# A change to a kernel

A Trainium2 kernel in raw Bass. Each change is traced through the code before it is run; then its result is given, and at the end why.

## The inputs

The reference program's inputs, by name, type and shape:

~~~text
L0_attn_x: float32 [16, 512, 256]
L0_attn_w_qkv: float32 [256, 3072]
L0_attn_w_out: float32 [1024, 256]
L0_attn_q_scale: float32 [64]
L0_attn_k_scale: float32 [64]
L0_ffn_weight_int8: int8 [256, 256]
L0_ffn_weight_scale: float32 [256, 1]
L0_ffn_bias: float32 [256]
L1_attn_wq: float32 [256, 16, 64]
L1_attn_bq: float32 [16, 64]
L1_attn_wk: float32 [256, 16, 64]
L1_attn_bk: float32 [16, 64]
L1_attn_wv: float32 [256, 16, 64]
L1_attn_bv: float32 [16, 64]
L1_attn_wo: float32 [16, 64, 256]
L1_attn_bo: float32 [256]
L1_ffn_fast_b: float32 [16, 16]
L1_ffn_w_fc: float32 [1024, 256]
L1_ffn_w_proj: float32 [256, 1024]
L1_ffn_u: float32 [1024, 16]
L1_ffn_v: float32 [16, 256]
L1_ffn_gate: float32 []
~~~

## The kernel

This version passes the check below. Parts that the changes do not touch are left out, as marked.

~~~python
import itertools
import math
from contextlib import ExitStack
import numpy as np
import concourse.bass as bass
from concourse import mybir
from concourse.alu_op_type import AluOpType as ALU
F32 = mybir.dt.float32
F32R = mybir.dt.float32r
BF16 = mybir.dt.bfloat16
INT8, INT32 = (mybir.dt.int8, mybir.dt.int32)
ACT = mybir.ActivationFunctionType
AX = mybir.AxisListType
P = 128
B, S, DIM = (16, 512, 256)
# ... lines 16 to 20 left out
WS = 128
NW = S // WS
# ... lines 23 to 87 left out
def run_attention(nc, io, mem, psum):
    SC, TP, PJ, QK = (psum['sc'], psum['tp'], psum['pj'], psum['qk'])
    def spare(i):
        pair, w = divmod(i, NW)
        return w == 3 and pair % PAIRS not in (0, 6)
    def tp_bank(h, i):
        return TP if h == 0 else QK if spare(i) else SC[0][0]
    g = semaphores(nc, 'att', 'x_in', 'x_keep', 'xt_pe', 'xh_act', 'xl_dve', 'pj_pe', 'sq_act', 'rot_dve',
        'rot_pool', 'raw_dve', 'ss_dve', 'rl_act', 'rn_act', 'kn_pool', 'qt_pe', 'qt_dve', 'kt_pe', 'kt_act',
        'sc_pe', 'sm_dve', 'e_act', 'rc_dve', 'exn_pool', 't_pe', 'pt_act', 'pt_dve', 'pv_pe', 'ot_act', 'op_pe',
# ... lines 98 to 104 left out
    def span(w):
        lo, hi = (max(0, w - 1), min(NW - 1, w + 1))
# ... lines 107 to 121 left out
    class Half:
        def __init__(self, b, p, u, first, last):
            self.b, self.p, self.u, self.first, self.last = (b, p, u, first, last)
            self.pair = PAIRS * b + p
            self.window, self.w = (NW * self.pair + 2 * u, 2 * u)
            self.next_window, self.next_w = (self.window + 2, 2 - 2 * u)
# ... lines 128 to 180 left out
    def rotary(t, j):
        return mem['rot'][:, t, 2 * j:2 * j + 2, :].unsqueeze(2).to_broadcast([P, 2, 2, DH])
    w1_in = [nc.alloc_semaphore(f'att_w1_in{k}') for k in range(2)]
    W1_FIRST, W1_COUNT = (8, 2 * DC * 2)
    w1_hi, w1_lo = (mem[k][:, :, :, :].rearrange('p w c n -> p (w c n)') for k in ('w1_hi', 'w1_lo'))
    w1_raw = [flat(mem['xin'])[:, k * 512:(k + 1) * 512] for k in range(2)]
    def w1_columns(k):
        return slice(k * 512, (k + 1) * 512)
    def w1_piece(at):
        k = 2 * at.p + at.u - W1_FIRST
        return k if at.last and 0 <= k < W1_COUNT else None
    def x_bank(seq, k):
        return TP if (seq, k) == (0, 1) else QK
    def pe_x(e, seq, k):
        if seq:
            e.wait_ge(g['x_in'], 16 * seq)
        else:
            e.wait_ge(x_first[k], 16)
        if (seq, k) == (0, 0):
            e.wait_ge(g['ident_in'], 16)
        for c in range(DC):
            for t in range(2):
                col = (2 * c + t) * P
                last = e.transpose(x_bank(seq, k)[:, col:col + P], mem['xin'][:, 2 * k + t, c * P:(c + 1) * P],
                    ident[:, :])
        last.then_inc(g['xt_pe'], 1)
    def pe_project(e, seq, m, p, t, c):
        if p == 0 and t % 2 == 0 and c == 0:
            e.wait_ge(g['xl_dve'], 2 * seq + 1 + t // 2)
        if c == 0 and due(TT * m + t - 1):
            e.wait_ge(g['rot_dve'], TT * m + t - 1)
        if (seq, t, c) == (0, 0, 0):
            piece = [p in pairs for pairs in PIECES].index(True)
            e.wait_ge(g['wl_pool'], piece + 1)
            e.wait_ge(g['wl_dve'], piece + 1)
        for k, (a, w) in enumerate(((xhi, whi), (xhi, wlo), (xlo, whi))):
            last = e.matmul(PJ[t % 2][:, 0:3 * PW], a[:, c, t * P:(t + 1) * P],
                w[:, c, p * 3 * PW:(p + 1) * 3 * PW], start=c == 0 and k == 0, stop=c == DC - 1 and k == 2,
                skip_group_check=True)
        if c == DC - 1:
            last.then_inc(g['pj_pe'], 1)
    def pe_q_transpose(e, n, m, par):
        e.wait_ge(g['rot_pool'], TT * m + TT)
        if due(n):
            e.wait_ge(g['ot_act'], n)
        for t in range(TT):
            last = e.transpose(QK[:, t * P:(t + 1) * P], qr[par][:, t, 0:PW], ident[:, :])
        last.then_inc(g['qt_pe'], 1)
    def pe_k_transpose(e, m, par):
        e.wait_ge(g['qt_dve'], m + 1)
        e.wait_ge(g['kn_pool'], m + 1)
        for t in range(TT):
            last = e.transpose(QK[:, t * P:(t + 1) * P], qr[par][:, t, PW:2 * PW], ident[:, :])
        last.then_inc(g['kt_pe'], 1)
    def pe_scores(e, i, m, par, w):
        if w == 0:
            e.wait_ge(g['kt_act'], m + 1)
        for j in range(2):
            lo, hi, width = span(w + j)
            if due(2 * (i + j - 1)):
                e.wait_ge(g['sm_dve'], 2 * (i + j - 1))
            if j == 0 and due(i - 2):
                e.wait_ge(g['pt_dve'], i - 2)
            for h in range(2):
                e.matmul(SC[j][h][:, 0:width], qT[par][rows(h), (w + j) * WS:(w + j + 1) * WS],
                    kT[par][rows(h), lo * WS:(hi + 1) * WS], start=True, stop=True).then_inc(g['sc_pe'], 1)
    def pe_transpose_weights(e, i, w, h, follows):
        lo, hi, width = span(w)
        e.wait_ge(g['exn_pool'], 2 * i + h + 1)
        if due(i) and not (h and spare(i)):
            e.wait_ge(g['pt_dve' if h else 'pt_act'], i)
        if h and spare(i):
            seq, p = divmod(i // NW, PAIRS)
            if due(i // NW):
                e.wait_ge(g['ot_act'], i // NW)
            if p == 5 and seq + 1 < B:
                e.wait_ge(g['xl_dve'], 2 * (seq + 1) + 1)
        elif h and w % 2 == 0 and follows:
            e.wait_ge(g['sm_dve'], 2 * (i + 2) + 1)
        for k in range(hi - lo + 1):
# ... lines 261 to 270 stand in the diff
        last.then_inc(g['pv_pe'], 1)
    def pe_out_project(e, seq, k):
        if k:
            e.wait_ge(g['op_dve'], 2 * seq + 1)
        elif seq == 0:
            e.wait_ge(g['wo_in'], 16)
        for t in range(2):
            for c in range(HC):
                last = e.matmul(QK[:, t * DIM:(t + 1) * DIM], ot[:, c, (2 * k + t) * P:(2 * k + t + 1) * P],
                    wo[:, c, :], start=c == 0, stop=c == HC - 1)
        last.then_inc(g['op_pe'], 1)
    def pe_half(e, at):
        n, p, u, i, w = (at.pair, at.p, at.u, at.window, at.w)
        seq, pair = (at.b + (p + 2) // PAIRS, (p + 2) % PAIRS)
        if u == 0 and at.has_pair(-1):
            if p == 1 and not at.first:
                e.wait_ge(g['op_dve'], 2 * at.b)
            if p == 6 and not at.last:
                e.wait_ge(g['xl_dve'], 2 * (at.b + 1) + 1)
            pe_values(e, n - 1, (p - 1) % PAIRS)
        if at.has_next():
            pe_scores(e, at.next_window, n + u, at.next_par, at.next_w)
        if at.at(0, 1) and not at.first:
            pe_out_project(e, at.b - 1, 0)
        if not at.last:
            if at.at(5, 1):
                pe_x(e, at.b + 1, 0)
            if at.at(6, 1):
                pe_x(e, at.b + 1, 1)
        if u == 0:
            if at.has_pair(1):
                pe_q_transpose(e, n, n + 1, (p + 1) % 2)
            pe_transpose_weights(e, i, w, 0, at.has_next())
            if at.has_pair(2):
                pe_project(e, seq, n + 2, pair, w, 0)
                pe_project(e, seq, n + 2, pair, w, 1)
            pe_transpose_weights(e, i, w, 1, at.has_next())
            if at.has_pair(1):
                pe_k_transpose(e, n + 1, (p + 1) % 2)
            pe_transpose_weights(e, i + 1, w + 1, 0, at.has_next())
            pe_transpose_weights(e, i + 1, w + 1, 1, at.has_next())
            if at.has_pair(2):
                pe_project(e, seq, n + 2, pair, w + 1, 0)
                pe_project(e, seq, n + 2, pair, w + 1, 1)
        elif at.at(6, 1):
            pe_transpose_weights(e, i, w, 0, at.has_next())
            pe_transpose_weights(e, i, w, 1, at.has_next())
            pe_transpose_weights(e, i + 1, w + 1, 0, at.has_next())
            if at.has_pair(2):
                pe_project(e, seq, n + 2, pair, w, 0)
                pe_project(e, seq, n + 2, pair, w, 1)
            pe_transpose_weights(e, i + 1, w + 1, 1, at.has_next())
            if at.has_pair(2):
                pe_project(e, seq, n + 2, pair, w + 1, 0)
                pe_project(e, seq, n + 2, pair, w + 1, 1)
        else:
            pe_transpose_weights(e, i, w, 0, at.has_next())
            if at.has_pair(2):
                pe_project(e, seq, n + 2, pair, w, 0)
                pe_project(e, seq, n + 2, pair, w, 1)
            pe_transpose_weights(e, i, w, 1, at.has_next())
            if at.at(0, 1) and not at.first:
                pe_out_project(e, at.b - 1, 1)
            pe_transpose_weights(e, i + 1, w + 1, 0, at.has_next())
            if at.has_pair(2) and p == 0:
                pe_project(e, seq, n + 2, pair, w + 1, 0)
            pe_transpose_weights(e, i + 1, w + 1, 1, at.has_next())
            if at.has_pair(2) and p:
                pe_project(e, seq, n + 2, pair, w + 1, 0)
            if at.has_pair(2):
                pe_project(e, seq, n + 2, pair, w + 1, 1)
    def token_half(t, k):
        return t[:, :, 2 * k * P:(2 * k + 2) * P]
    def act_x(e, seq, k):
        e.wait_ge(g['xt_pe'], 2 * seq + k + 1)
        e.activation(token_half(xhi, k), x_bank(seq, k)[:, :].rearrange('p (c n) -> p c n', c=DC),
            ACT.Copy).then_inc(g['xh_act'], 1)
    def act_project(e, m, p, t):
        e.wait_ge(g['pj_pe'], TT * m + t + 1)
        e.activation(v[p % 4][:, t, :], PJ[t % 2][:, 2 * PW:3 * PW], ACT.Copy)
        e.activation(sq[:, t, :], PJ[t % 2][:, 0:2 * PW], ACT.Square).then_inc(g['sq_act'], 1)
    def act_norms(e, m, par):
# ... lines 353 to 355 left out
        e.activation(rn[:, par, :], rl[:, :], ACT.Exp, scale=-0.5).then_inc(g['rn_act'], 1)
    def act_k_evacuate(e, m, par):
        e.wait_ge(g['kt_pe'], m + 1)
        e.activation(kT[par][:, :], QK[:, :], ACT.Copy).then_inc(g['kt_act'], 1)
# ... lines 360 to 364 left out
    def act_evacuate_weights(e, i, w):
        lo, hi, width = span(w)
        e.wait_ge(g['t_pe'], 2 * i + 1)
        e.activation(pt_window(0, w), blocks(TP, w), ACT.Copy).then_inc(g['pt_act'], 1)
# ... lines 369 to 376 left out
    def act_half(e, at):
        n, p, u, i, w = (at.pair, at.p, at.u, at.window, at.w)
        ahead, next_i, next_w = (at.has_next(), at.next_window, at.next_w)
        if u == 0:
# ... lines 381 to 388 left out
            if ahead:
                act_exp(e, next_i, next_w, 0)
            act_evacuate_weights(e, i, w)
            if ahead:
                act_exp(e, next_i, next_w, 1)
                act_exp(e, next_i + 1, next_w + 1, 0)
# ... lines 395 to 399 left out
            if ahead:
                act_exp(e, next_i + 1, next_w + 1, 1)
        else:
# ... lines 403 to 410 left out
            if ahead:
                act_exp(e, next_i, next_w, 0)
                act_exp(e, next_i, next_w, 1)
                act_exp(e, next_i + 1, next_w + 1, 0)
            act_evacuate_weights(e, i + 1, w + 1)
            if ahead:
                act_exp(e, next_i + 1, next_w + 1, 1)
# ... lines 418 to 421 left out
        if w1_piece(at) is not None:
            act_next_weights(e, w1_piece(at))
    def dve_x(e, seq, k):
        e.wait_ge(g['xh_act'], 2 * seq + k + 1)
        e.tensor_tensor(token_half(xlo, k), x_bank(seq, k)[:, :].rearrange('p (c n) -> p c n', c=DC),
            token_half(xhi, k).bitcast(F32), ALU.subtract).then_inc(g['xl_dve'], 1)
    def dve_rotate(e, m, t):
        e.wait_ge(g['sq_act'], TT * m + t + 1)
        if due(TT * m + t - 1):
            e.wait_ge(g['rot_pool'], TT * m + t - 1)
        heads = 'p (k h d) -> p k h d'
        qk = PJ[t % 2][:, 0:2 * PW].rearrange(heads, k=2, h=2)
        e.tensor_tensor(ra[:, t % 2, :].rearrange(heads, k=2, h=2), qk, rotary(t, 0), ALU.mult)
        last = e.tensor_tensor(rb[:, t % 2, :].rearrange(heads, k=2, h=2), qk, rotary(t, 1), ALU.mult)
        last.then_inc(g['rot_dve'], 1)
    def dve_norms(e, m):
        e.wait_ge(g['sq_act'], TT * m + TT)
        e.tensor_reduce(ss[:, 0, :], sq[:, :, :].rearrange('p t (h d) -> p (t h) d', d=DH), AX.X,
            ALU.add).then_inc(g['raw_dve'], 1)
        e.wait_ge(g['raw_dve'], m + 1)
        e.tensor_scalar(ss[:, 1, :], ss[:, 0, :], NORM_FLOOR ** 2, None, ALU.max).then_inc(g['ss_dve'], 1)
    def dve_q_evacuate(e, m, par):
        e.wait_ge(g['qt_pe'], m + 1)
        e.tensor_copy(qT[par][:, :], QK[:, :]).then_inc(g['qt_dve'], 1)
    def dve_mask_max(e, i, par, w, h):
        lo, hi, width = span(w)
        off = (lo - w + 1) * WS
        e.wait_ge(g['sc_pe'], 2 * i + h + 1)
        if due(2 * i + h - 3):
            e.wait_ge(g['e_act'], 2 * i + h - 3)
        e.tensor_tensor_reduce(out=sm[h][w % 2][:, 0:width], in0=SC[w % 2][h][:, 0:width],
            in1=mem['mask'][:, off:off + width], scale=rn[:, par,
                4 * w + h:4 * w + h + 1], scalar=3e+38, op0=ALU.add,
            op1=ALU.min, accum_out=nm[:, w, h:h + 1]).then_inc(g['sm_dve'], 1)
    def dve_reciprocals(e, i, w):
        e.wait_ge(g['e_act'], 2 * i + 2)
        e.reciprocal(rc[:, w, :], rs[:, w, :]).then_inc(g['rc_dve'], 1)
    def dve_evacuate_weights(e, i, w):
        lo, hi, width = span(w)
        e.wait_ge(g['t_pe'], 2 * i + 2)
        e.tensor_copy(pt_window(1, w), blocks(tp_bank(1, i), w)).then_inc(g['pt_dve'], 1)
    def dve_residual(e, seq, k):
        e.wait_ge(g['op_pe'], 2 * seq + k + 1)
        if k == 0:
            e.wait_ge(g['x_keep'], 16 * (seq + 1))
            if due(seq):
                e.wait_ge(g['y_out'], 16 * seq)
        e.tensor_tensor(halves(mem['res'], k), QK[:, :], halves(mem['xres'], k), ALU.add).then_inc(g['op_dve'], 1)
    def dve_stats(e, seq, k):
        e.wait_ge(g['op_dve'], 2 * seq + k + 1)
        norm.stats(e, seq, mem['res'], (2 * k, 2 * k + 1))
    def dve_amax(e, seq, t):
        if t == 0:
            e.wait_ge(norm.sems['y_act'], seq + 1)
        col = TT * seq + t
        e.tensor_reduce(mem['amax'][:, col:col + 1], mem['res'][:, t, :], AX.X, ALU.max, apply_absolute_value=True)
    def dve_half(e, at):
        n, p, u, i, w = (at.pair, at.p, at.u, at.window, at.w)
        ahead, next_i, next_w, par = (at.has_next(), at.next_window, at.next_w, at.next_par)
        out = at.at(0, 1) and not at.first
        if u == 0 and at.has_pair(1):
            dve_rotate(e, n + 1, 3)
            dve_norms(e, n + 1)
        if u == 1 and at.has_pair(2):
            dve_rotate(e, n + 2, 1)
        if not at.first:
            if at.at(1, 0):
                dve_stats(e, at.b - 1, 1)
        if ahead:
            dve_mask_max(e, next_i, par, next_w, 0)
            dve_mask_max(e, next_i, par, next_w, 1)
        if not at.last:
            if at.at(5, 1):
                dve_x(e, at.b + 1, 0)
            if at.at(6, 1):
                dve_x(e, at.b + 1, 1)
        if u == 0 and at.has_pair(1):
            dve_q_evacuate(e, n + 1, (p + 1) % 2)
        if ahead:
            dve_mask_max(e, next_i + 1, par, next_w + 1, 0)
# ... lines 502 to 516 stand in the diff
            dve_weights_low(e, 3 + p // 2)
        if not at.first:
            for t, step in enumerate(((2, 1), (3, 0), (3, 1), (4, 0))):
                if at.at(*step):
                    dve_amax(e, at.b - 1, t)
    def pool_rotate(e, m, par, t):
        e.wait_ge(g['rot_dve'], TT * m + t + 1)
        half = 'p (h s d) -> p h s d'
        e.tensor_tensor(qr[par][:, t, :].rearrange(half, h=4, s=2), ra[:, t % 2, :].rearrange(half, h=4, s=2),
            rb[:, t % 2, :].rearrange(half, h=4, s=2)[:, :, ::-1, :], ALU.add).then_inc(g['rot_pool'], 1)
    def pool_k_norm(e, m, par):
        e.wait_ge(g['rn_act'], m + 1)
        e.wait_ge(g['rot_pool'], TT * m + TT)
        keys = qr[par][:, :, PW:2 * PW].rearrange('p t (h d) -> p t h d', d=DH)
        factor = rn[:, par, :].rearrange('p (t h) -> p t h', t=TT)[:, :, 2:4]
        e.tensor_tensor(keys, keys, factor.unsqueeze(3).to_broadcast([P, TT, 2, DH]),
            ALU.mult).then_inc(g['kn_pool'], 1)
    def pool_softmax(e, i, w):
        lo, hi, width = span(w)
        e.wait_ge(g['rc_dve'], i + 1)
        for h in range(2):
            row = ex[h][w][:, 0:width]
            e.tensor_scalar(row, row, 0.0, rc[:, w, h:h + 1], ALU.add, ALU.mult).then_inc(g['exn_pool'], 1)
    def pool_next_weights(e, k):
        e.wait_ge(g['w1_act'], k + 1)
        e.tensor_tensor(w1_lo[:, w1_columns(k)], w1_raw[k % 2], w1_hi[:, w1_columns(k)].bitcast(F32),
            ALU.subtract).then_inc(g['w1_pool'], 1)
    def pool_half(e, at):
        n, p, u, i, w = (at.pair, at.p, at.u, at.window, at.w)
        if u == 0 and at.has_pair(1):
            pool_rotate(e, n + 1, (p + 1) % 2, 3)
            pool_k_norm(e, n + 1, (p + 1) % 2)
        if u == 1 and at.has_pair(2):
            pool_rotate(e, n + 2, p % 2, 1)
        if at.has_next():
            pool_softmax(e, at.next_window, at.next_w)
            pool_softmax(e, at.next_window + 1, at.next_w + 1)
        if at.has_pair(2):
            pool_rotate(e, n + 2, p % 2, w)
        if at.at(1, 0) and not at.first:
            norm.rstd(e, at.b - 1)
        if at.first and (at.at(0, 1) or at.at(2, 1)):
            pool_weights_low(e, 3 + p // 2)
        if w1_piece(at) is not None:
            pool_next_weights(e, w1_piece(at))
    x_tiles = io['x'].rearrange('(b t p) d -> b p t d', t=TT, p=P)
    y_tiles = io['y1'].rearrange('(b t p) d -> b p t d', t=TT, p=P)
    with nc.Block() as block:
        @block.sync
        def _(e):
            def load(seq):
                e.wait_ge(g['xt_pe'], 2 * seq)
                e.dma_start(mem['xin'][:, :, :], x_tiles[seq]).then_inc(g['x_in'], 16)
            def keep(seq):
                e.wait_ge(g['op_dve'], 2 * seq)
                e.dma_start(mem['xres'][:, :, :], x_tiles[seq]).then_inc(g['x_keep'], 16)
            def store(seq):
                e.wait_ge(norm.sems['y_act'], seq + 1)
                e.dma_start(y_tiles[seq + 1], mem['res'][:, :, :]).then_inc(g['y_out'], 16)
            for k in range(2):
                e.dma_start(mem['xin'][:, 2 * k:2 * k + 2, :], x_tiles[0][:, 2 * k:2 * k + 2]).then_inc(x_first[k],
                    16)
            for k in range(len(PIECES)):
                dma_piece(e, k, 0)
                if k == 0:
                    e.dma_start(mem['trig'], io['trig'].rearrange('(t p) k d -> p t k d',
                        p=P)).then_inc(g['trig_in'], 16)
            for signal in w_in:
                e.wait_ge(signal, 16 * DC)
            e.dma_start(mem['wo'][:, :, :], io['wo0'].rearrange('(c p) n -> p c n', p=P)).then_inc(g['wo_in'], 16)
            e.dma_start(mem['xres'][:, :, :], x_tiles[0]).then_inc(g['x_keep'], 16)
            load(1)
            for b in range(B - 2):
                load(b + 2)
                keep(b + 1)
                store(b)
            keep(B - 1)
            store(B - 2)
            e.wait_ge(g['xt_pe'], 2 * B)
            raw = io['wqkv1'][:, DC:3 * DC, :].rearrange('p k n -> p (k n)')
# ... lines 597 to 649 left out
        def _(e):
# ... lines 651 to 665 left out
            for w in range(2):
                for h in range(2):
                    dve_mask_max(e, w, 0, w, h)
            for w in range(2):
                dve_reciprocals(e, w, w)
            run_halves(e, dve_half)
            for k in range(2):
                dve_residual(e, B - 1, k)
                dve_stats(e, B - 1, k)
# ... lines 675 to 695 left out
def attention_memory(nc, stack, shared):
    def sb(name, shape, dt=F32):
        return stack.enter_context(nc.sbuf_tensor('a_' + name, shape, dt))
    mem = {k: sb(k, v) for k, v in dict(scales=[P, 2, DH], rot=[P, TT, 4, DH], stage=[P, 3 * HD], wo=[P, HC, DIM],
        ot=[P, PAIRS, S], mask=[P, 3 * WS], half=[P, TT * 4], xin=[P, TT, DIM], xres=[P, TT, DIM], res=[P, TT,
            DIM], ra=[P, 2, 2 * PW], rb=[P, 2, 2 * PW],
        sq=[P, TT, 2 * PW], ss=[P, 2, TT * 4], rl=[P, TT * 4], rn=[P, 2, TT * 4], nm=[P, NW, 2], rs=[P, NW, 2],
        rc=[P, NW, 2], **Norm.buffers('ln1')).items()}
# ... lines 704 to 709 left out
    mem['weights'] = sb('pt', [P, 2 * NW * 3 * WS])
    pt = mem['weights'][:, :].rearrange('p (h k n) -> p h k n', h=2, k=NW)
# ... lines 712 to 722 left out
        'qk': ps('qk')}
def run_layers(nc, io, mem, psum):
# ... lines 725 to 1231 left out
        kv, at, square = (kv_unit(b, c), at_unit(b, c), square_unit(b, c))
# ... lines 1233 to 1330 left out
        e.tensor_scalar(mem['at'], mem['z'], factor, term, ALU.mult, ALU.add).then_inc(g['at_dve'], 1)
# ... lines 1332 to 1371 left out
    def dve_stats(e, norm, added, s, rows, k):
        e.wait_ge(g[added], 2 * s + k + 1)
        norm.stats(e, s, rows, (2 * k, 2 * k + 1))
# ... lines 1375 to 1380 left out
    def dve_last_step(e, c):
# ... lines 1382 to 1390 left out
        if c == 4:
            for k in range(2):
                dve_stats(e, n3, 'y3_pool', s, y3_rows(s), k)
    def dve_step(e, b, c):
        kv, at = (kv_unit(b, c), at_unit(b, c))
# ... lines 1396 to 1410 left out
        if c == 6 and inside(b - 1) and b < B:
            for k in range(2):
                dve_stats(e, n3, 'y3_pool', b - 1, y3_rows(b - 1), k)
# ... lines 1414 to 1427 left out
        if c in (1, 2) and inside(b - 3) and b < B:
            dve_stats(e, n4, 'y4_pool', b - 3, y3_rows(b - 3), c - 1)
        if c in (4, 5) and inside(b + 2):
            dve_stats(e, n2, 's2_pool', b + 2, y2_rows(b + 2), c - 4)
# ... lines 1432 to 1446 left out
        if c == 3 and b >= B:
            for k in range(2):
                dve_stats(e, n4, 'y4_pool', b - 3, y3_rows(b - 3), k)
# ... lines 1450 to 1504 left out
        square, at = (square_unit(b, c), at_unit(b, c))
# ... lines 1506 to 1702 left out
~~~

## The check

Each version is built for the chip and then run in the instruction-level simulator with its race detector on. The run must end, and the outputs must be finite and agree with the reference within bounds. A version can fail by a data race, a semaphore race, a deadlock, NaN or inf, wrong values, a read of memory that it has not written, or a refusal by the build. The simulator fills memory that was never written with NaN and refuses most reads of bytes that still belong to an earlier tile.

## Change 1, to the kernel above

~~~diff
--- before.py
+++ after.py
@@ -261,10 +261,11 @@
             last = e.transpose(tp_bank(h, i)[:, k * P:(k + 1) * P], ex[h][w][:, k * P:(k + 1) * P], ident[:, :])
         last.then_inc(g['t_pe'], 1)
     def pe_values(e, n, p):
-        e.wait_ge(g['pt_act'], NW * n + NW)
-        e.wait_ge(g['pt_dve'], NW * n + NW)
         for k in range(NW):
             lo, hi, width = span(k)
+            if k in (0, 2):
+                e.wait_ge(g['pt_act'], NW * n + NW - 1 + k // 2)
+                e.wait_ge(g['pt_dve'], NW * n + (NW if k or spare(NW * n + NW - 1) else NW - 1))
             for h in range(2):
                 last = e.matmul(QK[rows(h), lo * WS:(hi + 1) * WS], v[p % 4][:, k, rows(h)], pt_keys(h, k),
                     start=k == 0, stop=k == NW - 1, skip_group_check=True)
@@ -502,15 +503,21 @@
         if out:
             dve_residual(e, at.b - 1, 0)
         dve_evacuate_weights(e, i, w)
-        if ahead:
+        if ahead and u == 1 and spare(i + 1):
+            dve_evacuate_weights(e, i + 1, w + 1)
             dve_mask_max(e, next_i + 1, par, next_w + 1, 1)
             dve_reciprocals(e, next_i, next_w)
-        if out:
-            dve_stats(e, at.b - 1, 0)
-            dve_residual(e, at.b - 1, 1)
-        dve_evacuate_weights(e, i + 1, w + 1)
-        if ahead:
             dve_reciprocals(e, next_i + 1, next_w + 1)
+        else:
+            if ahead:
+                dve_mask_max(e, next_i + 1, par, next_w + 1, 1)
+                dve_reciprocals(e, next_i, next_w)
+            if out:
+                dve_stats(e, at.b - 1, 0)
+                dve_residual(e, at.b - 1, 1)
+            dve_evacuate_weights(e, i + 1, w + 1)
+            if ahead:
+                dve_reciprocals(e, next_i + 1, next_w + 1)
         if at.has_pair(2):
             dve_rotate(e, n + 2, w)
         if at.first and (at.at(0, 1) or at.at(2, 1)):
~~~

### Trace

1. Hunks in order.
 - Hunk 1, `pe_values`: the two waits `>= NW*n+NW` on `pt_act` and `pt_dve` leave the head. Waits now stand at k=0 and k=2. Memory: the `pt` weights and bank QK.
 - Hunk 2, `dve_half`: when `ahead and u == 1 and spare(i + 1)`, `dve_evacuate_weights(i + 1)` moves ahead of `dve_mask_max(next_i + 1, ..., 1)` and `dve_reciprocals(next_i)`. Otherwise the order is the old one. Touched: `pt_dve`, `sm_dve`, `rc_dve`, QK, SC[1][1], `pt`, `rc`.

2. Values of the new waits, with NW = 512//128 = 4.
 - At k=0: `pt_act >= 4n+3`. `pt_dve >= 4n+4` if window 4n+3 is spare, else 4n+3.
 - At k=2: `4n + 4 - 1 + 1 = 4n+4` for ACT, and `NW` for DVE.
 - One increment comes per window, so 4n+3 means windows 0, 1 and 2 of pair n are evacuated.

3. Which windows do the matmuls at k=0 and k=1 need? The output is `QK[rows(h), lo * WS:(hi + 1) * WS]` with `span(k)`. Key block 0 feeds query windows 0 and 1; key block 1 feeds windows 0, 1 and 2. Key block 2 needs windows 1 to 3, and block 3 needs 2 and 3. So 4n+3 suffices for k<2, and 4n+4 is awaited before k=2.

4. Can window 3's evacuation, still running, write bytes that k=0 or k=1 reads? The view is `rearrange('p (h k n) -> p h k n', h=2, k=NW)`, with 3*WS columns per k. Window 3 spans key blocks 2 and 3. If k is the key block, as the operand `pt_keys(h, k)` indicates, its writes stay in blocks 2 and 3. The bodies of `pt_window` and `pt_keys` are left out, so the exact column is not shown.

5. QK at k=0: the `start` matmul overwrites the bank early, so each earlier reader of QK must be done. By pair of `pe_values(n)`, with the preceding half being (p,1) of that pair:
 - Pairs 1 to 5 and 7: window 3, h=1 is transposed to QK (`tp_bank`: `QK if spare(i)`). DVE reads it and brings `pt_dve` to 4n+4. The new wait uses exactly NW when spare, so that reader is closed.
 - Pair 0: `pe_out_project(k=1)` used QK, and DVE reads it in `dve_residual(b-1, 1)`. `e.wait_ge(g['op_dve'], 2 * at.b)` at p==1 demands both residuals. In b=0 there is no output projection.
 - Pair 5 also had `pe_x(b+1, 0)`. `xl_dve >= 2*(b+1)+1` is awaited both at p==6 and before the spare transpose.

6. Pair 6 is not spare, and `pe_x(b+1, 1)` filled QK in half (6,1). No `xl_dve` wait stands at p==7. Is the reader still covered by `pt_dve >= 4n+3`? In `dve_half`, `dve_x(e, at.b + 1, 1)` precedes `dve_evacuate_weights(e, i, w)` with w=2, whose increment makes 4n+3. The Trainium skill's PSUM page calls the VectorE queue strict FIFO. That order, which is not a visibility fence, is enough for a read followed by another engine's write. The ACT reader `act_x` is closed by `xh_act`, which `dve_x` awaits. The previous wait leaned on the same chain, one evacuation later.

7. K transposes in QK: the ACT reader is closed by `e.wait_ge(g['kt_act'], m + 1)` in `pe_scores` with w=0, issued at u=1, before `pe_values` in the next half. Window 3's late evacuations of pairs 0 and 6 read SC[0][0] and TP, which `pe_values` does not write. No bank is shared.

8. Accumulation: no other QK instruction sits between k=1 and k=2, only waits. `start=k == 0` still comes first in each quadrant set, so the bits behave as before.

9. Hunk 2, deadlock question: can `t_pe >= 2(i+1)+2` be met before `mask_max(next_i+1, 1)`? Take pair 1, u=1: i=6, i+1=7, next_i=8. DVE now waits for `t_pe >= 16`. PE order in that half:
 - `pe_scores(8)`: j=0 waits `sm_dve >= 14` and `pt_dve >= 6`; j=1 waits `sm_dve >= 16`. All come from earlier halves (windows up to 7).
 - Transpose (6,0), then project pair 3 with t=2, waiting `rot_dve >= 13`. `dve_rotate(n+2, 1)`, at the head of this half, gives 14.
 - Transpose (6,1): `sm_dve >= 2*8+1 = 17`, given by `mask_max(8, 0)`, which is still earlier.
 - Transpose (7,0): `pt_act >= 7`, that is, window 6 evacuated by ACT.
 - Transpose (7,1), spare: `exn_pool >= 16` and `ot_act >= 1`.
 None needs `sm_dve = 20`, the moved mask's increment.

10. Does Pool or ACT close the cycle indirectly? `exn_pool` 16 follows `rc_dve >= 8`, made by DVE's `reciprocals(next_i + 1)` in half (1,0), an earlier half. ACT runs `act_exp(8,0)`, `act_exp(8,1)` and `act_exp(9,0)` before evacuating window 7. Those need `sm_dve` up to 19, and `mask_max(9, 0)` is placed before `evacuate(i)`. `act_exp(9,1)` comes after ACT's evacuation and holds up no transpose of window 7. ACT lines 403 to 410 are left out; window 6's evacuation must be there, because `pt_act` is counted in order.

11. p==5: the spare transpose additionally waits `xl_dve >= 2(seq+1)+1`, supplied by `dve_x(b+1, 0)` earlier in this DVE half. For p≠0 the t=3 projection comes after transpose (i+1,1), and its `rot_dve >= 4m+2` is met already. p==0 and p==6 are not spare and keep the old DVE order.

12. Lost work? The new branch omits `dve_stats` and `dve_residual` under `out`, which requires `at.at(0, 1)`; pair%8==0 is not spare. The last half has `ahead` false, so the else branch evacuates window i+1 without masks. Counts of `sm_dve`, `pt_dve` and `rc_dve` are unchanged.

13. Did a PE wait on `pt_dve` stand in for the mask's completion? `mask_max(next_i+1, 1)` reads SC[1][1]. Its next writer is `pe_scores` j=1, with its own `sm_dve >= 2i`; in half (2,0), i=10 requires 20, the moved mask. The `sm` buffer is guarded by `e_act`. `rn` of that parity is rewritten only after the `dve_norms` of a later half.

14. Is the earlier write of `pt` window 3 safe against `pe_values(n-1)`? It awaits `t_pe` of a transpose issued after `pe_values(n-1)` on PE, where matmuls complete in program order. The `rc` rewrite by `dve_reciprocals(next_i)` now follows a stronger `t_pe` wait than before. No new operand or shape appears, so the build meets nothing new.

15. Weighing. The riskiest new access is the k=0 matmul into QK after the weaker `pt_dve` wait. The spare condition closes it for six pairs, `op_dve` for pair 0, and the position of `dve_x` before `evacuate(i)` for pair 6. The moved evacuation forms no cycle in the printed lines. What remains is the unseen `pt_window` layout and the ACT lines. The forecast is that the version passes.

Verdict before the run: it passes the check (chance of passing: 90 in 100).

### Result

The version passed the check. It also gave the right result on a Trainium2 chip.

## Why change 1 passed

A near version failed with a data race:

~~~text
PsumBankConflict: PSUM bank conflict (core 0): PE WRITE(qk) and the earlier DVE READ(qk) both use PSUM bank 7, partitions 0-31, and nothing orders them: the earlier instruction is DVE instruction #99 and engine PE is only synchronized with DVE instructions through #98.
Prior Instruction I-9235 : DVE TensorCopy wait:S[att_t_pe]>=16 out=[dt.float32@a_pt_set+2560:[[3072, 128], [256, 2], [1, 128]]] in=[dt.float32@qk_set:[[512, 128], [1, 256]]]  update:S[att_pt_dve]++1
[cut]
~~~

From that version to this one:

~~~diff
--- before.py
+++ after.py
@@ -266,5 +266,5 @@
             if k in (0, 2):
                 e.wait_ge(g['pt_act'], NW * n + NW - 1 + k // 2)
-                e.wait_ge(g['pt_dve'], NW * n + NW - 1 + k // 2)
+                e.wait_ge(g['pt_dve'], NW * n + (NW if k or spare(NW * n + NW - 1) else NW - 1))
             for h in range(2):
                 last = e.matmul(QK[rows(h), lo * WS:(hi + 1) * WS], v[p % 4][:, k, rows(h)], pt_keys(h, k),
~~~

The easiest place to break is the matmul at k=0 in `pe_values`, which writes bank QK before the pair's last evacuation need be finished. The weights it needs are covered by 4n+3, since key blocks 0 and 1 involve only windows 0 to 2. QK is a separate matter. In a spare window `tp_bank` puts the h=1 transposes in QK, and `dve_evacuate_weights` reads them there.

The line that keeps it right is `(NW if k or spare(NW * n + NW - 1) else NW - 1)`: for spare windows it asks for all four evacuations before the first write. The near version asked for `NW * n + NW - 1 + k // 2`, which is 7 for pair 1 at k=0. Its message names the TensorCopy with `wait:S[att_t_pe]>=16`. From `2 * i + 2` that is i=7, the spare window of pair 1, reading QK, and nothing orders PE's write after it. The rule that nothing may leave these two accesses to one bank unordered comes from the message; the PSUM page also says to guard by bank and quadrant.

The printed output address, offset 2560 with step 256, lands in key blocks 2 and 3 of h=1. That window's writes therefore miss the blocks read at k=0 and k=1.

In pair 1 the moved evacuation in DVE needs only `sm_dve` values up to 19, before the moved mask's 20, so no cycle forms in the printed lines.

The trace in hindsight. The forecast was right, and step 5 decided it: it named the spare window's read of QK and the count NW that closes it. Step 6 is false in "The previous wait leaned on the same chain". In half (6,1) `pe_project` is called with p=0, t=2, c=0 and waits `xl_dve` at 2*seq+2, with seq = b+1. PE thus already waits for `dve_x(b+1, 1)` directly. Step 15 repeats the slip by crediting the position of `dve_x` for pair 6. Step 4 rested on the left-out `pt_window`; the message's address confirms its layout for window 3. Step 10 rested on left-out ACT lines; the pass settles that no deadlock arises there in the simulator.

To carry over. When a wait before an accumulation group is split by which inputs each matmul needs, check separately what the wait protected in the output bank, here the spare windows whose transposes are read from that same bank.
